# Summing part of the second layer's gather early, inside attention group 3, with results parked in DRAM and added back at the end

A Trainium2 kernel in raw Bass, reviewed for correctness before it was run.

## The reference

~~~python
import numpy as np
import jax
import jax.numpy as jnp
def _softmax(x, axis=-1):
    return jax.nn.softmax(x, axis=axis)
def _gelu(x):
    return jax.nn.gelu(x, approximate=True)
def _silu(x):
    return jax.nn.silu(x)
def _sigmoid(x):
    return jax.nn.sigmoid(x)
def _layernorm(x, axis=-1, eps=1e-05):
    m = jnp.mean(x, axis=axis, keepdims=True)
    v = jnp.var(x, axis=axis, keepdims=True)
    return (x - m) / jnp.sqrt(v + eps)
def _scatter_add(tgt, idx, src, axis=0):
    return tgt.at[idx].add(src)
def _segment_sum(src, seg, n):
    return jax.ops.segment_sum(src, seg, n)
kernel_name = 'mk_adj_preln_d2_adj_r2_8cb5dd'
def setup_inputs(seed: int=0):
    np.random.seed(seed)
    _w = jnp.asarray
    def _rec_inputs():
        import jax
        import jax.numpy as jnp
        _gk = jax.random.key(seed)
        x = -9.806e-05 + 1 * jax.random.normal(jax.random.fold_in(_gk, 1), (4096, 64), jnp.float32)
        _a = jax.random.bernoulli(jax.random.fold_in(_gk, 2), 0.00390625, (4096, 4096))
        _a = jnp.logical_or(_a, jnp.swapaxes(_a, -1, -2))
        _a = jnp.logical_or(_a, jnp.eye(4096, dtype=bool))
        adj = _a.astype(jnp.int32)
        return (x, adj)
    x, adj = _rec_inputs()
    def _L0_gnn_setup():
        import jax, jax.numpy as jnp
        import numpy as np
        ALPHA = 0.2
        NEG_BIG = -9000000000000000.0
        key = jax.random.key(seed)
        k1, k2, k3, k4, k5 = jax.random.split(key, 5)
        N, M, F_in, F_out = (4096, 4096, 64, 64)
        item_embs = jax.random.normal(k1, (N, F_in), dtype=jnp.float32)
        entity_embs = jax.random.normal(k2, (M, F_in), dtype=jnp.float32)
        adj = jax.random.randint(k3, (N, M), 0, 2, dtype=jnp.int32)
        W = jax.random.normal(k4, (F_in, F_out), dtype=jnp.float32)
        a = jax.random.normal(k5, (2 * F_out, 1), dtype=jnp.float32)
        return {'item_embs': item_embs, 'entity_embs': entity_embs, 'adj': adj, 'W': W, 'a': a}
    _L0_gnn_all = _L0_gnn_setup()
    _L0_gnn_in = {k: v for k, v in _L0_gnn_all.items() if k in ('entity_embs', 'W', 'a')}
    del _L0_gnn_all
    def _L1_gnn_setup():
        import jax, jax.numpy as jnp
        import numpy as np
        N = 8192
        D = 64
        key = jax.random.key(seed)
        k1, k2, k3 = jax.random.split(key, 3)
        x = jax.random.normal(k1, (N, D), dtype=jnp.float32)
        adj_mat = jax.random.randint(k2, (N, N), 0, 2, dtype=jnp.int32)
        U = jax.random.normal(k3, (D, D), dtype=jnp.float32)
        return {'x': x, 'adj_mat': adj_mat, 'U': U}
    _L1_gnn_all = _L1_gnn_setup()
    _L1_gnn_in = {k: v for k, v in _L1_gnn_all.items() if k in ('U',)}
    del _L1_gnn_all
    return {'x': x, 'adj': adj, 'L0_gnn_entity_embs': _L0_gnn_in['entity_embs'], 'L0_gnn_W': _L0_gnn_in['W'], 'L0_gnn_a': _L0_gnn_in['a'], 'L1_gnn_U': _L1_gnn_in['U']}
def reference(x, adj, L0_gnn_entity_embs, L0_gnn_W, L0_gnn_a, L1_gnn_U):
    import jax
    import jax.numpy as jnp
    def _L0_gnn_ref(item_embs, entity_embs, adj, W, a):
        import jax, jax.numpy as jnp
        import numpy as np
        ALPHA = 0.2
        NEG_BIG = -9000000000000000.0
        F_out = W.shape[1]
        Wh = item_embs @ W
        We = entity_embs @ W
        a1 = a[:F_out, 0]
        a2 = a[F_out:, 0]
        scores = (Wh @ a1)[:, None] + (We @ a2)[None, :]
        e = jnp.where(scores > 0, scores, ALPHA * scores)
        e = jnp.where(adj > 0, e, NEG_BIG)
        attention = jax.nn.softmax(e, axis=1)
        entity_emb_weighted = attention @ entity_embs
        h_prime = entity_emb_weighted + item_embs
        return jax.nn.elu(h_prime)
    def _L1_gnn_ref(x, adj_mat, U):
        import jax, jax.numpy as jnp
        import numpy as np
        N = 8192
        D = 64
        a = adj_mat.astype(x.dtype)
        deg = a.sum(axis=0)
        agg = jnp.einsum('ji,jd->id', a, x)
        out = jax.nn.relu(agg @ U.T / deg[:, None])
        return out
    h = jnp.maximum(_layernorm(x, axis=-1), 0.0)
    x = x + _L0_gnn_ref(h, L0_gnn_entity_embs, adj, L0_gnn_W, L0_gnn_a)
    h = jnp.maximum(_layernorm(x, axis=-1), 0.0)
    x = x + _L1_gnn_ref(h, adj, L1_gnn_U)
    return x
_drawn_inputs = setup_inputs
def setup_inputs(seed=0):
    import zlib
    import numpy as np
    out = dict(_drawn_inputs(seed))
    spreads = {}
    factors = {}
    for name, (base, spread) in spreads.items():
        noise = np.random.default_rng([zlib.crc32(name.encode()), seed]).standard_normal(out[name].shape)
        drawn = base * np.exp(spread * noise) if base else spread * noise
        out[name] = jnp.asarray(drawn.astype(out[name].dtype))
    for name, factor in factors.items():
        out[name] = (out[name] * factor).astype(out[name].dtype)
    return out
~~~

## The kernel before

This version passed the check below.

Parts that the change does not touch are left out, as marked.

~~~python
from contextlib import ExitStack
import numpy as np
import concourse.bass as bass
from concourse import mybir
def graph_layers_kernel(nc: bass.Bass, x, adj, V, W, a, U, out):
    fp32, fp16, bf16, fp8 = mybir.dt.float32, mybir.dt.float16, mybir.dt.bfloat16, mybir.dt.float8e4
    uint8 = mybir.dt.uint8
    ALU = mybir.AluOpType
    ACT = mybir.ActivationFunctionType
    AX = mybir.AxisListType
    P = 128
    N, D = x.shape
    M = V.shape[0]
    NC = M // P
    R = 125
    NB = 33
    SHORT, LONG = 29, 4
    EDGE = SHORT * (R - 1)
    SLOPE = 0.2
    EPS = 1e-5
    H2SCALE = 4096.0
    BIG = float(2 ** 26)
    ROUND = 1.5 * 2 ** 23 * 8
    HALF = M // 2
    SLACK = 2.0 ** -10
    ONE = 56.0
    FOUR_ONES = float(np.array([0x38383838], dtype=np.uint32).view(np.float32)[0])
    ONES_FIRST = 5
    E_SLOTS, Q_SLOTS, BI_SLOTS = 3, 2, 2
    G = 4
    NG = NC // G
    PARTS = 4
    def first_row(b):
        return b * (R - 1) if b <= SHORT else EDGE + (b - SHORT) * R
    def rows_of(b):
        return R - 1 if b < SHORT else R
    GROUPS = [(0, 3), (3, 9)] + [(9 + 8 * i, 17 + 8 * i) for i in range(3)]
    NI = len(GROUPS)
    TILES = [(i, c) for i in range(NI) for c in range(NC)]
    DVE_TILES = [(29, 31),
# ... lines 41 to 44 left out
    ON_ACT = [c not in DVE_TILES[i] for i, c in TILES]
    GUARD_TILES = [(7, 8, 9, 10, 13, 15, 15, 16, 16, 19, 20, 21),
# ... lines 47 to 49 left out
    WHEN = {
# ... lines 51 to 77 left out
        'copy_u': (5, None, None, None, None),
        'turn_s': (13, 13, 7, 10, None),
        'copy_s': (15, 7, 18, 12, None),
    }
    MASK_COLUMNS = (64, 64, 64, 64, 64)
    LAST = NI - 1
    E_COLUMNS = 64
    ACROSS = 384
    OUTS = [(3 * i, 3 * i + 3) for i in range(10)] + [(30, 32)]
    EARLY = 24
    PART_A = 6
    TINY = 1e-30
    T_ON_ACT, T_ON_DVE = (0, 2, 4, 5, 6, 7), (1, 3)
    LN_PARTS = [(0, 1), (1, 9), (9, 17), (17, 25), (25, 33)]
    v_view = V.rearrange("(c p) d -> p c d", p=P)
    x_short = bass.AP(tensor=x.tensor, offset=x.offset, ap=[[D, P], [(R - 1) * D, SHORT], [1, D]])
    ctx = ExitStack()
    with ctx:
        def sb(name, shape, dt=fp32):
            return ctx.enter_context(nc.sbuf_tensor(name, shape, dt))
        def ps(name, shape):
            return ctx.enter_context(nc.psum_tensor(name, shape, fp32))
        def sem(name):
            return ctx.enter_context(nc.semaphore(name))
# ... lines 102 to 138 left out
        u_squares, u_inverse, u_norm = (columns[0:D, k:k + 1] for k in range(3))
        t_low, t_slack, shift_one = (columns[0:1, k:k + 1] for k in range(3, 6))
        t_min, shift = columns[:, 6:7], columns[:, 7:8]
        adj_bytes = adj_sb[:, :, :].rearrange("p b m -> p (b m)").bitcast(uint8).rearrange("p (b m) -> p b m", m=M)
        adj_words = adj_sb[:, :, :].rearrange("p b m -> p (b m)").bitcast(fp32).rearrange("p (b m) -> p b m", m=M // 4)
        a_rows = [arena[:, 3, :], second_row[:, :]]
        t_halves = scratch[:, 704:736].bitcast(bf16)
        t_hi, t_lo = t_halves[:, 0:NC], t_halves[:, NC:2 * NC]
        junk = scratch[:, 0:512].bitcast(uint8)
        s_dram = nc.dram_tensor("s_dram", (NI, 8 * R), fp32, kind="Internal").ap()
        x1_dram = nc.dram_tensor("x1_dram", (N, D), fp32, kind="Internal").ap()
        x1_chunks = x1_dram.rearrange("(c p) d -> p c d", p=P)
        v_wa = arena[:, :, :].rearrange("p s c -> p (s c)")[:, 0:M // 2].rearrange("p (c d) -> p c d", d=D)
        wa_rep = scratch[0:D, 0:2 * P].rearrange("p (h c) -> p h c", h=2)
        g_sb = g_all[:, :, 0:D]
        h2 = g_all[:, :, :].rearrange("p b d -> p (b d)").bitcast(fp16).rearrange("p (b d) -> p b d", d=2 * D + 2)
        a_all = buf_a[0:D, 0:2, :]
        w_times_a = buf_a[0:D, 2:4, :]
        w_sb = buf_a[0:D, 4, :]
# ... lines 158 to 197 left out
        sum2_done, mean2_done, cen2_done, sq2_done = sem("sum2_done"), sem("mean2_done"), sem("cen2_done"), sem("sq2_done")
        squares2_summed, var2_done, rstd2_done = sem("squares2_summed"), sem("var2_done"), sem("rstd2_done")
        h2_done, hi_done, lo_done = sem("h2_done"), sem("hi_done"), sem("lo_done")
        h2_turned, h2_turned_copied, h2_multiplied, h2_copied = (sem("h2_turned"), sem("h2_turned_copied"),
                                                                 sem("h2_multiplied"), sem("h2_copied"))
        u_squared, u_summed, u_bounded, u_inverted = sem("u_squared"), sem("u_summed"), sem("u_bounded"), sem("u_inverted")
        u_scaled, ones_made = sem("u_scaled"), sem("ones_made")
        gathered, rdeg_done, halves_added, scaled = sem("gathered"), sem("rdeg_done"), sem("halves_added"), sem("scaled")
        widened, fin_done = sem("widened"), sem("fin_done")
        x1_stored, x1_early, x1_late = sem("x1_stored"), sem("x1_early"), sem("x1_late")
        block = ctx.enter_context(nc.Block())
        def att(i):
            nb = GROUPS[i][1] - GROUPS[i][0]
            n_banks, in_bank = (2, nb // 2) if nb > 4 else (1, nb)
            return w[:, i % 2 * 2:i % 2 * 2 + n_banks, 0:in_bank * (D + 1)].rearrange("p h (k d) -> p h k d", d=D + 1)
        def turned_at(i):
            return w[:, i % 2 * 2, :]
        def product_at(i):
            return w[:, i % 2 * 2 + 1, :]
        def across(i):
            return (product_at(i - 2) if i >= 2 else z1)[:, ACROSS:ACROSS + R]
        def first_rows():
            return w[:, 3, 0:(GROUPS[0][1] - GROUPS[0][0]) * R]
        def wide(col, n, d=D):
            return col.unsqueeze(2).to_broadcast([R, n, d])
        def part(tensor, nb):
            return tensor[:, :, 0:nb // 2 * R] if nb > 4 else tensor[:, 0, 0:nb * R]
        def place(nb, k):
# ... lines 226 to 249 left out
            return WHEN[what][i] == c
        def guards_at(i, c):
            if i + 1 >= NI:
                return []
            first, last = GROUPS[i + 1]
            pieces = [(b, h) for b in range(first, last) for h in range(2)]
            return [piece for piece, tile in zip(pieces, GUARD_TILES[i]) if tile == c]
        def out_bank(o):
            return banks[(0, 1, 2, 3, 4, 5, 6, 7)[o % 8]]
        def sums(o):
            c0, c1 = OUTS[o]
            return out_bank(o)[:, 0:(c1 - c0) * (2 * D + 1)].rearrange("p (k d) -> p k d", d=2 * D + 1)
        @block.sync
        def _(sp):
            def load_v(i):
                chunks = slice(i * NC // PARTS, (i + 1) * NC // PARTS)
                sp.dma_start(v_sb[:, chunks, 0:D], v_view[:, chunks, :]).then_inc(v_in[i], 16)
            sp.dma_start(w_sb, W[:, :]).then_inc(wa_in, 16)
            load_v(1)
            load_v(3)
            sp.dma_start(x_sb[:, 0:SHORT, :], x_short).then_inc(x_in, 16)
            sp.dma_start(x_sb[0:R, SHORT:NB, :], x[EDGE:N, :].rearrange("(k p) d -> p k d", p=R)).then_inc(x_in, 16)
            for h in range(2):
                sp.dma_start(u_sb[:, h * D:(h + 1) * D], U[:, :]).then_inc(u_in, 16)
            for i in range(1, NI):
                b0, b1 = GROUPS[i]
                width = (b1 - b0) * R
                sp.wait_ge(s_copied, i)
                sp.dma_start(s_dram[i, 0:width].rearrange("(k p) -> k p", p=R), s_rows[0:b1 - b0, :]).then_inc(s_stored, 16)
                sp.wait_ge(s_stored, 16 * i)
                if i >= 2:
                    sp.wait_ge(summed, sums_to(NC * (i - 1)))
                    sp.wait_ge(relued, relus_to(NC * (i - 1)))
                sp.dma_start(a_rows[i % 2][:, 0:width], s_dram[i:i + 1, 0:width].to_broadcast([P, width])).then_inc(a_loaded, 16)
                sp.wait_ge(halves_copied, i)
                if i >= BI_SLOTS:
                    sp.wait_ge(masked, NC * (i - BI_SLOTS + 1))
                for h in range(2):
                    sp.dma_start(bi[126 + h:127 + h, i % BI_SLOTS, 0:b1 - b0, :],
                                 half_rows[h * (b1 - b0):(h + 1) * (b1 - b0), :]).then_inc(bi_loaded, 16)
            def store_x1(b0, b1):
                rows = rows_of(b0)
                to = x1_dram[first_row(b0):first_row(b0) + (b1 - b0) * rows, :].rearrange("(k p) d -> p k d", p=rows)
                sp.dma_start(to, x_sb[0:rows, b0:b1, :]).then_inc(x1_stored, 16)
            for i in range(NI - 1):
                sp.wait_ge(mean2_done, i + 1)
                store_x1(*GROUPS[i])
            sp.wait_ge(weighed, NC * NI)
            sp.wait_ge(x1_stored, 16 * (NI - 1))
            sp.dma_start(v_sb[:, 0:EARLY, 0:D], x1_chunks[:, 0:EARLY, :]).then_inc(x1_early, 16)
            sp.wait_ge(mean2_done, NI)
            store_x1(GROUPS[-1][0], SHORT)
            store_x1(SHORT, NB)
            sp.wait_ge(x1_stored, 16 * (NI + 1))
            sp.dma_start(v_sb[:, EARLY:NC, 0:D], x1_chunks[:, EARLY:NC, :]).then_inc(x1_late, 16)
            for o, (c0, c1) in enumerate(OUTS):
                to = out[c0 * P:c1 * P, :].rearrange("(c p) d -> p c d", p=P)
                sp.wait_ge(fin_done, o + 1)
                sp.dma_start(to, v_sb[:, c0:c1, 0:D]).then_inc(out_stored, 16)
            sp.wait_ge(out_stored, 16 * len(OUTS))
        @block.gpsimd
        def _(pool):
# ... lines 312 to 325 left out
            def load(b):
                pool.wait_ge(ones_set, b + 1)
                nc.gpsimd.dma_start(adj_sb[0:R, b, :], adj[first_row(b):first_row(b) + R, :]).then_inc(adj_in[b], 16)
            nc.gpsimd.memset(ident[:, :], 0.0).then_inc(consts, 1)
            pool.wait_ge(consts, 1)
# ... lines 331 to 377 left out
            def base(i):
                b0, b1 = GROUPS[i]
                nb = b1 - b0
                pool.wait_ge(r1_ready, i + 1)
                pool.wait_ge(h1_weighted, i + 1)
                pool.wait_ge(rstd1_done, min(i + 2, NI))
# ... lines 384 to 392 left out
            def close_sum(i):
                b0, b1 = GROUPS[i]
                pool.wait_ge(g_done, min(i + 2, NI))
                if i == NI - 1:
                    pool.wait_ge(lo_done, i)
                pool.wait_ge(hp_done, i + 1)
                nc.gpsimd.tensor_tensor(buf_a[0:R, 0:b1 - b0, :], buf_a[0:R, 0:b1 - b0, :], g_sb[0:R, b0:b1, :], ALU.add)\
                    .then_inc(hpg_done, 1)
# ... lines 401 to 430 left out
            pool.wait_ge(u_bounded, 1)
            pool.wait_ge(ones_made, 1)
            nc.gpsimd.tensor_tensor(u_inverse[:, :], u_squares[:, :], minus_half[0:D, 0:1], ALU.pow).then_inc(u_inverted, 1)
            power(1)
# ... lines 435 to 461 left out
        def _(act):
            act.dma_start(a_all.rearrange("p h d -> p (h d)"), a.rearrange("m o -> (m o)").partition_broadcast(D))\
                .then_inc(wa_in, 16)
            for i in (0, 2):
                chunks = slice(i * NC // PARTS, (i + 1) * NC // PARTS)
                act.dma_start(v_sb[:, chunks, 0:D], v_view[:, chunks, :]).then_inc(v_in[i], 16)
            act.wait_ge(wa_summed, 1)
            for h in range(2):
                nc.scalar.activation(wa_rep[:, h, :], wa_sb[:, h:h + 1].to_broadcast([D, P]), ACT.Copy)\
                    .then_inc(wa_repeated, 1)
            def square1(i):
                b0, b1 = GROUPS[i]
                act.wait_ge(centred, i + 1)
                if i >= 1:
                    act.wait_ge(squares_summed, i)
                if i == 0:
                    act.wait_ge(wa_rows, 1)
                if i == 1:
                    act.wait_ge(s_done, 1)
                if i >= 2:
                    act.wait_ge(s_done, i)
                if i >= 3:
                    act.wait_ge(h2_multiplied, i - 2)
                nc.scalar.activation(squares(i), g_sb[0:R, b0:b1, :], ACT.Square).then_inc(squared, 1)
            act.wait_ge(wa_rows, 1)
            for h in range(2):
                nc.scalar.activation(wa_row[:, h, :], w[:, 0, h * D:(h + 1) * D], ACT.Copy, scale=(SLOPE - 1.0, 1.0)[h])\
                    .then_inc(wa_rows_copied, 1)
            act.wait_ge(t_summed, PARTS)
            nc.scalar.activation(b_col[:, :], t_col[:, :], ACT.Copy, scale=1.0 - SLOPE).then_inc(t_scaled, 1)
            nc.scalar.activation(t02[:, :], t_col[:, :], ACT.Copy, scale=SLOPE).then_inc(t_scaled, 1)
            nc.scalar.activation(minus_b[:, :], t_col[:, :], ACT.Copy, scale=SLOPE - 1.0).then_inc(t_scaled, 1)
            square1(0)
            for g in T_ON_ACT:
                act.wait_ge(shift_done, 1)
                act.wait_ge(t_made, g + 1)
                nc.scalar.activation(t_row[:, g * 512:(g + 1) * 512], banks[g], ACT.Identity, bias=shift[:, 0:1])\
                    .then_inc(t_copied_act, 1)
            def copy_shifts():
                nb = GROUPS[0][1] - GROUPS[0][0]
                act.wait_ge(shifts_turned, 1)
                nc.scalar.activation(bi[96:P, 0, 0:nb, :].rearrange("p b c -> p (b c)"), first_rows()[96:P], ACT.Copy)\
                    .then_inc(bi_made, 1)
            def copy_halves(i):
                nb = GROUPS[i][1] - GROUPS[i][0]
                act.wait_ge(halves_turned, i)
                if i >= 2:
                    act.wait_ge(bi_loaded, 32 * (i - 1))
                nc.scalar.activation(half_rows[0:2 * nb, :], across(i)[32:32 + 2 * nb], ACT.Copy).then_inc(halves_copied, 1)
            def copy_rows():
                nb = GROUPS[0][1] - GROUPS[0][0]
                act.wait_ge(a_made, 1)
                nc.scalar.activation(a_part(0, nb), first_rows(), ACT.Copy).then_inc(a_copied, 1)
            def exp_hp(i):
                nb = GROUPS[i][1] - GROUPS[i][0]
                act.wait_ge(hpg_done, i + 1)
                act.wait_ge(g_done, min(i + 2, NI))
                act.wait_ge(s_done, min(i + 3, NI))
                nc.scalar.activation(buf_b[0:R, 0:nb, :], buf_a[0:R, 0:nb, :], ACT.Exp).then_inc(ex_done, 1)
            def square2(i):
                nb = GROUPS[i][1] - GROUPS[i][0]
                act.wait_ge(cen2_done, i + 1)
                nc.scalar.activation(buf_b[0:R, 0:nb, :], buf_a[0:R, 0:nb, :], ACT.Square).then_inc(sq2_done, 1)
            def copy_turned(i):
                nb = GROUPS[i][1] - GROUPS[i][0]
                act.wait_ge(h2_turned, i + 1)
                both = nb // 2 * R
                if nb % 2:
                    nc.scalar.activation(h_t[0:D, both:both + R], turned_at(i)[0:D, both:both + R], ACT.Copy)
                nc.scalar.activation(h_t[:, 0:both], turned_at(i)[:, 0:both], ACT.Copy).then_inc(h2_turned_copied, 1)
            def high(i):
                b0, b1 = GROUPS[i]
                product = product_at(i)[0:R, 0:(b1 - b0) * D].rearrange("p (b d) -> p b d", d=D)
                act.wait_ge(h2_multiplied, i + 1)
                nc.scalar.activation(h2[0:R, b0:b1, 0:D], product, ACT.Copy).then_inc(hi_done, 1)
                nc.scalar.activation(buf_a[0:R, 0:b1 - b0, :], product, ACT.Copy).then_inc(h2_copied, 1)
            def exponentials(n, nb, c):
                if ON_ACT[n]:
                    act.wait_ge(masked, n + 1)
                    nc.scalar.activation(e_part(n, nb), part(q[n % Q_SLOTS], nb), ACT.Exp, bias=t_col[:, c:c + 1])\
                        .then_inc(exped, 1)
                    return
                act.wait_ge(summed, sums_to(n + 1))
                nc.scalar.activation(e_part(n, nb), e_part(n, nb), ACT.Exp, bias=t02[:, c:c + 1])\
                    .then_inc(exped, 1)
            def relu(n):
                i, c = TILES[n]
                nb = GROUPS[i][1] - GROUPS[i][0]
                if n >= Q_SLOTS and ON_ACT[n - Q_SLOTS]:
                    act.wait_ge(exped, n - Q_SLOTS + 1)
                if n < Q_SLOTS:
                    act.wait_ge(r1_ready, 1)
                if c == min(k for k in range(NC) if k not in DVE_TILES[i]):
                    wait_for_row(act, i)
                nc.scalar.activation(part(q[n % Q_SLOTS], nb), a_part(i, nb), ACT.Relu, bias=minus_b[:, c:c + 1]).then_inc(relued, 1)
            copy_rows()
# ... lines 558 to 561 left out
            for n, (i, c) in enumerate(TILES):
# ... lines 563 to 572 left out
                if i == 0:
                    if at('squared_0', i, c):
                        square1(1)
                    if at('copy_u', i, c):
                        act.wait_ge(u_turned, 1)
                        for h in range(2):
                            nc.scalar.activation(uu[h * D:(h + 1) * D, h * D:(h + 1) * D], z1[h * D:(h + 1) * D, 0:D], ACT.Copy)\
                                .then_inc(u_copied, 1)
                        nc.scalar.activation(u_scale[:, :], z1[:, D:2 * D], ACT.Copy, scale=1.0 / H2SCALE).then_inc(u_copied, 1)
                if i + 2 < NI:
                    if at('squared', i, c):
                        square1(i + 2)
                if i + 1 < NI:
                    if at('copy_r', i, c):
                        copy_halves(i + 1)
                if n + 2 < len(TILES) and ON_ACT[n + 2]:
                    relu(n + 2)
            exp_hp(NI - 1)
            square2(NI - 1)
            copy_turned(NI - 1)
            high(NI - 1)
        @block.vector
        def _(dve):
            nc.vector.memset(turn[:, 0:3, 29:30], -BIG).then_inc(consts_dve, 1)
            nc.vector.memset(bi[96:P, :, :, :], -BIG).then_inc(consts_dve, 1)
# ... lines 598 to 600 left out
            dve.wait_ge(wa_product, 1)
            nc.vector.tensor_reduce(wa_sb[:, :], w_times_a, AX.X, ALU.add).then_inc(wa_summed, 1)
            dve.wait_ge(consts, 2)
            nc.vector.tensor_scalar(turn[0:R, 0:3, 0:29], ident[0:R, 96:R].unsqueeze(1).to_broadcast([R, 3, 29]), BIG, None, ALU.mult)\
# ... lines 605 to 609 left out
            def centre(i):
                b0, b1 = GROUPS[i]
                mean, part_x = stat_a[0:R, b0:b1], x_sb[0:R, b0:b1, :]
                nc.vector.tensor_reduce(mean, part_x, AX.X, ALU.add).then_inc(sum1_done, 1)
                dve.wait_ge(sum1_done, i + 1)
                nc.vector.tensor_scalar(mean, mean, 1.0 / D, None, ALU.mult).then_inc(mean1_done, 1)
                dve.wait_ge(mean1_done, i + 1)
                nc.vector.tensor_tensor(g_sb[0:R, b0:b1, :], part_x, wide(mean, b1 - b0), ALU.subtract).then_inc(centred, 1)
            def variance(i):
# ... lines 619 to 623 left out
                dve.wait_ge(squares_summed, i + 1)
                nc.vector.tensor_scalar(var, var, 1.0 / D, EPS, ALU.mult, ALU.add).then_inc(var1_done, 1)
            def scale(i):
                b0, b1 = GROUPS[i]
# ... lines 628 to 637 left out
            def sum_t(k):
# ... lines 639 to 641 left out
                else:
                    dve.wait_ge(v_weighted_pool, k // 2 + 1)
                nc.vector.tensor_reduce(t_col[:, chunks], v_wa[:, chunks, :], AX.X, ALU.add).then_inc(t_summed, 1)
            nc.vector.tensor_copy(ident16[:, :], ident[:, :]).then_inc(consts_dve, 1)
            weighted(1)
# ... lines 647 to 665 left out
            dve.wait_ge(shift_made, 1)
            nc.vector.tensor_scalar(shift[:, :], z1[:, 0:1], 1.0, None, ALU.add).then_inc(shift_done, 1)
            variance(0)
            dve.wait_ge(shift_done, 1)
# ... lines 670 to 673 left out
            def guard(b, h):
                half = slice(h * HALF, (h + 1) * HALF)
                if b == 0 and h == 0:
                    dve.wait_ge(t_copied_act, 2)
                    dve.wait_ge(t_copied_dve, len(T_ON_DVE))
                if b == 0 and h == 1:
                    dve.wait_ge(t_copied_act, len(T_ON_ACT))
                order = b * 2 + h
                if order >= 1:
# ... lines 683 to 688 left out
            def sum_s(i):
                b0, b1 = GROUPS[i]
                dve.wait_ge(h1_weighted, i + 1)
                weighted_h = (buf_a if i == 0 else buf_b)[0:R, 0:b1 - b0, :]
                nc.vector.tensor_reduce(s08[0:R, b0:b1], weighted_h, AX.X, ALU.add).then_inc(s_done, 1)
            def copy_s(i):
                nb = GROUPS[i][1] - GROUPS[i][0]
# ... lines 696 to 731 left out
            def normalise(i):
# ... lines 733 to 744 left out
                nc.vector.tensor_tensor(buf_a[0:R, 0:nb, :].rearrange("p (h k) d -> p h k d", h=banks_of), att(i)[0:R, :, :, 0:D],
                                        rden8[0:R, 0:nb].rearrange(by_bank, h=banks_of).unsqueeze(3)
                                        .to_broadcast([R, banks_of, nb // banks_of, D]), ALU.mult).then_inc(hp_done, 1)
            def elu(i):
                b0, b1 = GROUPS[i]
# ... lines 750 to 752 left out
                nc.vector.scalar_tensor_tensor(out=part_x, in0=buf_a[0:R, 0:nb, :], scalar=0.0, in1=part_x,
                                               op0=ALU.max, op1=ALU.add).then_inc(pos_done, 1)
            def elu_below(i):
                b0, b1 = GROUPS[i]
# ... lines 757 to 760 left out
                nc.vector.scalar_tensor_tensor(out=part_x, in0=buf_b[0:R, 0:nb, :], scalar=1.0, in1=part_x,
                                               op0=ALU.min, op1=ALU.add).then_inc(x1_done, 1)
                dve.wait_ge(x1_done, i + 1)
                nc.vector.tensor_reduce(stat_b[0:R, b0:b1], part_x, AX.X, ALU.add).then_inc(sum2_done, 1)
                dve.wait_ge(sum2_done, i + 1)
                nc.vector.tensor_scalar(stat_a[0:R, b0:b1], stat_b[0:R, b0:b1], 1.0 / D, None, ALU.mult).then_inc(mean2_done, 1)
            def spread(i):
                b0, b1 = GROUPS[i]
                var = stat_b[0:R, b0:b1]
                dve.wait_ge(sq2_done, i + 1)
                nc.vector.tensor_reduce(var, buf_b[0:R, 0:b1 - b0, :], AX.X, ALU.add).then_inc(squares2_summed, 1)
                dve.wait_ge(squares2_summed, i + 1)
                nc.vector.tensor_scalar(var, var, H2SCALE ** -2 / D, EPS * H2SCALE ** -2, ALU.mult, ALU.add).then_inc(var2_done, 1)
            def scale2(i):
                b0, b1 = GROUPS[i]
# ... lines 776 to 787 left out
            for n, (i, c) in enumerate(TILES):
# ... lines 789 to 803 left out
                if i == 0:
                    if at('square_u', i, c):
                        dve.wait_ge(u_in, 32)
                        nc.vector.tensor_tensor(u_times_u, u_sb[:, 0:D], u_sb[:, 0:D], ALU.mult).then_inc(u_squared, 1)
                        dve.wait_ge(u_squared, 1)
                        nc.vector.tensor_reduce(u_squares[:, :], u_times_u, AX.X, ALU.add).then_inc(u_summed, 1)
                        dve.wait_ge(u_summed, 1)
                        nc.vector.tensor_scalar(u_squares[:, :], u_squares[:, :], TINY, None, ALU.max).then_inc(u_bounded, 1)
# ... lines 812 to 843 left out
            scale2(NI - 1)
            dve.wait_ge(lo_done, NI)
            dve.wait_ge(u_copied, 3)
            for o, (c0, c1) in enumerate(OUTS):
                n_out = c1 - c0
                mine = buf_a[:, o % 2 * 4:o % 2 * 4 + n_out, :]
                dve.wait_ge(gathered, o + 1)
                if o >= 1:
                    dve.wait_ge(scaled, o)
                nc.vector.reciprocal(rdeg[:, 0:n_out].unsqueeze(2), sums(o)[:, :, 2 * D:2 * D + 1]).then_inc(rdeg_done, 1)
                if o >= 2:
                    dve.wait_ge(fin_done, o - 1)
                nc.vector.tensor_reduce(mine, sums(o)[:, :, 0:2 * D].rearrange("p k (h d) -> p k d h", h=2), AX.X, ALU.add)\
                    .then_inc(halves_added, 1)
                dve.wait_ge(halves_added, o + 1)
                dve.wait_ge(rdeg_done, o + 1)
                nc.vector.scalar_tensor_tensor(out=mine, in0=mine, scalar=0.0, in1=rdeg[:, 0:n_out].unsqueeze(2).to_broadcast([P, n_out, D]),
                                               op0=ALU.max, op1=ALU.mult).then_inc(scaled, 1)
                dve.wait_ge(scaled, o + 1)
# ... lines 863 to 869 left out
                nc.vector.scalar_tensor_tensor(out=v_sb[:, c0:c1, 0:D], in0=mine, scalar=-1.0, in1=v_sb[:, c0:c1, 0:D],
                                               op0=ALU.add, op1=ALU.add).then_inc(fin_done, 1)
        @block.tensor
        def _(pe):
            def turn_over(out_ap, in_ap, rows):
                return nc.tensor.transpose(out_ap, in_ap, ident[0:rows, 0:rows])
            pe.wait_ge(consts, 6)
            pe.wait_ge(wa_repeated, 2)
            for h in range(2):
                last = nc.tensor.matmul(w[:, 0, h * D:(h + 1) * D], wa_rep[:, h, :], ident[0:D, 0:D], start=True, stop=True)
            last.then_inc(wa_rows, 1)
            pe.wait_ge(t_summed, 1)
            for k in range(8):
# ... lines 883 to 887 left out
            for g in range(NG):
                if g == 2:
                    pe.wait_ge(shift_one_done, 1)
                    nc.tensor.matmul(z1[:, 0:1], mean_w[0:1, :], shift_one[:, :], start=True, stop=True).then_inc(shift_made, 1)
                if g == 6:
                    pe.wait_ge(wa_rows_copied, 2)
                if g >= 6:
                    pe.wait_ge(shift_done, 1)
                for c in range(g * G, g * G + G):
                    to = banks[g][:, c % G * P:(c % G + 1) * P]
                    nc.tensor.matmul(to, t_hi[:, c:c + 1].to_broadcast([P, P]), ident16[:, :], start=(c % G == 0), stop=False)
                    last = nc.tensor.matmul(to, t_lo[:, c:c + 1].to_broadcast([P, P]), ident16[:, :], start=False,
                                            stop=(c % G == G - 1))
                last.then_inc(t_made, 1)
            def mean_v(k):
                if k == 0:
# ... lines 904 to 906 left out
                if k == 3:
                    last.then_inc(v_summed, 1)
            def turn_u():
                pe.wait_ge(u_scaled, 2)
# ... lines 911 to 913 left out
            def turn_shifts():
                pe.wait_ge(r1_ready, 1)
                pe.wait_ge(a_copied, 1)
                nb = GROUPS[0][1] - GROUPS[0][0]
                for k in range(nb):
                    last = nc.tensor.matmul(first_rows()[96:P, k * R:(k + 1) * R], turn[0:R, k, :], ident16[0:R, 0:R],
                                            start=True, stop=True)
                last.then_inc(shifts_turned, 1)
            def turn_halves(i):
                nb = GROUPS[i][1] - GROUPS[i][0]
                pe.wait_ge(r1_ready, i + 1)
                if i >= 2:
                    pe.wait_ge(h2_copied, i - 1)
# ... lines 927 to 930 left out
            def turn_s(i):
# ... lines 932 to 935 left out
                nc.tensor.matmul(across(i)[0:b1 - b0], s08[0:R, b0:b1], ident[0:R, 0:R], start=True, stop=True)\
                    .then_inc(s_turned, 1)
            def rows():
                b0, b1 = GROUPS[0]
                pe.wait_ge(s_done, 1)
                pe.wait_ge(t_copied_act, len(T_ON_ACT))
                pe.wait_ge(t_copied_dve, len(T_ON_DVE))
                for k in range(b1 - b0):
                    last = nc.tensor.matmul(first_rows()[:, k * R:(k + 1) * R], s08[0:R, b0 + k:b0 + k + 1].to_broadcast([R, P]),
                                            ident[0:R, 0:R], start=True, stop=True)
                last.then_inc(a_made, 1)
            def mask(n, i, c):
                b0, b1 = GROUPS[i]
# ... lines 949 to 962 left out
                for k in range(nb):
# ... lines 964 to 970 left out
                    if again and closes:
                        for e in range(0, P, width):
                            weights = adj_sb[:, b0 + k, c * P + e:c * P + e + width]
                            last = nc.tensor.matmul(q[n % Q_SLOTS][e:e + width, bank, in_bank * R:4 * R], weights,
                                                    bi[:, i % BI_SLOTS, k, :], start=False, stop=True)
                last.then_inc(masked, 1)
            def attend(n, i, c):
                nb = GROUPS[i][1] - GROUPS[i][0]
                in_bank = nb // 2 if nb > 4 else nb
                e = e_slot(n, nb)
                pe.wait_ge(exped, n + 1)
                if c == 0 and i == 1:
                    pe.wait_ge(vmean_done, 1)
                if c == 0 and i >= 2:
                    pe.wait_ge(h2_copied, i - 1)
                    pe.wait_ge(halves_copied, i)
                for k in range(nb):
                    bank, place_in = k // in_bank, k % in_bank
                    for e0 in range(0, R, E_COLUMNS):
                        e1 = min(e0 + E_COLUMNS, R)
                        last = nc.tensor.matmul(att(i)[e0:e1, bank, place_in, :], e[:, k * R + e0:k * R + e1], v_sb[:, c, :],
                                                start=(c == 0 and place_in == 0), stop=(c == NC - 1 and place_in == in_bank - 1))
                last.then_inc(weighed, 1)
            def turn_h2(i):
                nb = GROUPS[i][1] - GROUPS[i][0]
                pe.wait_ge(h2_done, i + 1)
                both = nb // 2
                if nb % 2:
                    turn_over(turned_at(i)[0:D, both * R:(both + 1) * R], buf_a[0:R, 2 * both, :], R)
                for k in range(both):
                    last = turn_over(turned_at(i)[:, k * R:(k + 1) * R], buf_a[0:R, 2 * k:2 * k + 2, :].rearrange("p b d -> p (b d)"), R)
                last.then_inc(h2_turned, 1)
            def times_u(i):
                nb = GROUPS[i][1] - GROUPS[i][0]
                pe.wait_ge(h2_turned_copied, i + 1)
                pe.wait_ge(s_copied, min(i + 2, NI - 1))
                both = nb // 2
                if i == 0:
                    pe.wait_ge(u_copied, 3)
                if nb % 2:
                    nc.tensor.matmul(product_at(i)[0:R, both * P:both * P + D], h_t[0:D, both * R:(both + 1) * R], uu[0:D, 0:D],
                                     start=True, stop=True)
                for k in range(both):
                    last = nc.tensor.matmul(product_at(i)[0:R, k * P:(k + 1) * P], h_t[:, k * R:(k + 1) * R], uu[:, :], start=True, stop=True)
                last.then_inc(h2_multiplied, 1)
            rows()
            for k in range(4):
                mean_v(k)
            turn_shifts()
            for n, (i, c) in enumerate(TILES):
                mask(n, i, c)
                if n >= 2:
                    attend(n - 2, *TILES[n - 2])
                if at('turn_h2', i, c):
                    turn_h2(i - 1)
                if at('times_u', i, c):
                    times_u(i - 1)
                if i == 0:
                    if at('turn_u', i, c):
                        turn_u()
                if i + 1 < NI:
                    if at('turn_s', i, c):
                        turn_s(i + 1)
# ... lines 1034 to 1037 left out
            def gather(o, first, last_one):
                c0, c1 = OUTS[o]
                if o >= 8:
                    pe.wait_ge(fin_done, o - 7)
                for c in range(c0, c1):
                    for b in range(first, last_one):
                        rows = rows_of(b)
                        done = nc.tensor.matmul(out_bank(o)[:, (c - c0) * (2 * D + 1):(c - c0 + 1) * (2 * D + 1)],
                                                adj_sb[0:rows, b, c * P:(c + 1) * P], h2[0:rows, b, 0:2 * D + 1],
                                                start=(b == 0 and c == c0), stop=(b == NB - 1 and c == c1 - 1))
                if last_one == NB:
                    done.then_inc(gathered, 1)
            late = GROUPS[-1][0]
            pe.wait_ge(exped, len(TILES))
            pe.wait_ge(lo_done, NI - 1)
            pe.wait_ge(ones_made, 1)
            for o in (0, 1, 2, 3):
                gather(o, 0, late)
            turn_h2(NI - 1)
            gather(4, 0, late)
            times_u(NI - 1)
            gather(5, 0, late)
            pe.wait_ge(lo_done, NI)
            for o in range(PART_A):
                gather(o, late, NB)
            for o in range(PART_A, len(OUTS)):
                gather(o, 0, NB)
_INS = ['x', 'adj', 'L0_gnn_entity_embs', 'L0_gnn_W', 'L0_gnn_a', 'L1_gnn_U']
_OUTS = [((4096, 64), 'float32')]
def kernel(**inputs):
    import numpy as _np
    import concourse.bacc as _bacc
    from concourse import mybir as _mybir
    from concourse.bass_utils import run_bass_kernel_spmd as _run
    nc = _bacc.Bacc("TRN2", target_bir_lowering=False, num_devices=1)
    arrays, args = {}, []
    for name in _INS:
        a = _np.ascontiguousarray(inputs[name])
        arrays[f"in_{name}_dram"] = a
        args.append(nc.dram_tensor(f"in_{name}_dram", a.shape, _mybir.dt.from_np(a.dtype), kind="ExternalInput").ap())
    for i, (shape, dtype) in enumerate(_OUTS):
        dt = _mybir.dt.from_np(_np.dtype(dtype))
        args.append(nc.dram_tensor(f"out_{i}_dram", shape, dt, kind="ExternalOutput").ap())
# ... lines 1081 to 1084 left out
~~~

## The change

The second layer's gather runs as a long PE tail after attention. This version moves blocks 0 to 8 of output groups 4 to 10 into the tiles of attention group 3, where the PE has slack, using the PSUM bank freed when group 2 is normalised. ScalarE copies each finished partial sum into a stage over dead `x_sb` columns, and the sync queue saves it to DRAM. Once the guards no longer need `t_row`, all partial sums are loaded there, and VectorE adds them to the shortened gathers.

~~~diff
--- before.py
+++ after.py
@@ -83,8 +83,13 @@
     LAST = NI - 1
     E_COLUMNS = 64
     ACROSS = 384
     OUTS = [(3 * i, 3 * i + 3) for i in range(10)] + [(30, 32)]
+    AHEAD = (4, 5, 6, 7, 8, 9, 10)
+    AHEAD_IN, AHEAD_BLOCKS = 3, 9
+    AHEAD_TILES = (3, 4, 5, 7, 8, 9, 11, 12, 13, 15, 16, 17, 19, 20, 21, 23, 24, 25, 27, 28)
+    AHEAD_COPIES = (6, 10, 14, 18, 22, 26, 28)
+    SAVES = (2, 4, 1)
     EARLY = 24
     PART_A = 6
     TINY = 1e-30
     T_ON_ACT, T_ON_DVE = (0, 2, 4, 5, 6, 7), (1, 3)
@@ -144,8 +149,11 @@
         a_rows = [arena[:, 3, :], second_row[:, :]]
         t_halves = scratch[:, 704:736].bitcast(bf16)
         t_hi, t_lo = t_halves[:, 0:NC], t_halves[:, NC:2 * NC]
         junk = scratch[:, 0:512].bitcast(uint8)
+        saved = t_row[:, 0:len(AHEAD) * 3 * (2 * D + 1)]
+        stage = x_sb[:, :, :].rearrange("p b d -> p (b d)")[:, 0:3 * (2 * D + 1)]
+        saved_dram = nc.dram_tensor("saved_dram", (P, len(AHEAD) * 3 * (2 * D + 1)), fp32, kind="Internal").ap()
         s_dram = nc.dram_tensor("s_dram", (NI, 8 * R), fp32, kind="Internal").ap()
         x1_dram = nc.dram_tensor("x1_dram", (N, D), fp32, kind="Internal").ap()
         x1_chunks = x1_dram.rearrange("(c p) d -> p c d", p=P)
         v_wa = arena[:, :, :].rearrange("p s c -> p (s c)")[:, 0:M // 2].rearrange("p (c d) -> p c d", d=D)
@@ -203,16 +211,18 @@
         u_squared, u_summed, u_bounded, u_inverted = sem("u_squared"), sem("u_summed"), sem("u_bounded"), sem("u_inverted")
         u_scaled, ones_made = sem("u_scaled"), sem("ones_made")
         gathered, rdeg_done, halves_added, scaled = sem("gathered"), sem("rdeg_done"), sem("halves_added"), sem("scaled")
         widened, fin_done = sem("widened"), sem("fin_done")
+        part_summed, part_copied, part_saved = sem("part_summed"), sem("part_copied"), sem("part_saved")
+        part_loaded, part_added = sem("part_loaded"), sem("part_added")
         x1_stored, x1_early, x1_late = sem("x1_stored"), sem("x1_early"), sem("x1_late")
         block = ctx.enter_context(nc.Block())
         def att(i):
             nb = GROUPS[i][1] - GROUPS[i][0]
             n_banks, in_bank = (2, nb // 2) if nb > 4 else (1, nb)
             return w[:, i % 2 * 2:i % 2 * 2 + n_banks, 0:in_bank * (D + 1)].rearrange("p h (k d) -> p h k d", d=D + 1)
         def turned_at(i):
-            return w[:, i % 2 * 2, :]
+            return w[:, i % 2 * 2 + (i == AHEAD_IN - 1), :]
         def product_at(i):
             return w[:, i % 2 * 2 + 1, :]
         def across(i):
             return (product_at(i - 2) if i >= 2 else z1)[:, ACROSS:ACROSS + R]
@@ -255,11 +265,21 @@
             pieces = [(b, h) for b in range(first, last) for h in range(2)]
             return [piece for piece, tile in zip(pieces, GUARD_TILES[i]) if tile == c]
         def out_bank(o):
             return banks[(0, 1, 2, 3, 4, 5, 6, 7)[o % 8]]
+        def ahead_bank():
+            return w[:, (AHEAD_IN - 1) % 2 * 2, :]
+        def fresh_sums(o):
+            c0, c1 = OUTS[o]
+            return out_bank(o)[:, 0:(c1 - c0) * (2 * D + 1)]
         def sums(o):
+            return (saved_sums(o) if o in AHEAD else fresh_sums(o)).rearrange("p (k d) -> p k d", d=2 * D + 1)
+        def saved_sums(o):
             c0, c1 = OUTS[o]
-            return out_bank(o)[:, 0:(c1 - c0) * (2 * D + 1)].rearrange("p (k d) -> p k d", d=2 * D + 1)
+            first = AHEAD.index(o) * 3 * (2 * D + 1)
+            return saved[:, first:first + (c1 - c0) * (2 * D + 1)]
+        def blocks_ahead(o):
+            return AHEAD_BLOCKS if o in AHEAD else 0
         @block.sync
         def _(sp):
             def load_v(i):
                 chunks = slice(i * NC // PARTS, (i + 1) * NC // PARTS)
@@ -270,29 +290,46 @@
             sp.dma_start(x_sb[:, 0:SHORT, :], x_short).then_inc(x_in, 16)
             sp.dma_start(x_sb[0:R, SHORT:NB, :], x[EDGE:N, :].rearrange("(k p) d -> p k d", p=R)).then_inc(x_in, 16)
             for h in range(2):
                 sp.dma_start(u_sb[:, h * D:(h + 1) * D], U[:, :]).then_inc(u_in, 16)
+            def save(first, n):
+                for k in range(first, first + n):
+                    c0, c1 = OUTS[AHEAD[k]]
+                    sp.wait_ge(part_copied, k + 1)
+                    first = k * 3 * (2 * D + 1)
+                    sp.dma_start(saved_dram[:, first:first + (c1 - c0) * (2 * D + 1)], stage[:, 0:(c1 - c0) * (2 * D + 1)]).then_inc(part_saved, 16)
+            def store_x1(b0, b1):
+                rows = rows_of(b0)
+                to = x1_dram[first_row(b0):first_row(b0) + (b1 - b0) * rows, :].rearrange("(k p) d -> p k d", p=rows)
+                sp.dma_start(to, x_sb[0:rows, b0:b1, :]).then_inc(x1_stored, 16)
             for i in range(1, NI):
                 b0, b1 = GROUPS[i]
                 width = (b1 - b0) * R
+                if 2 <= i < NI - 1:
+                    sp.wait_ge(mean2_done, i - 1)
+                    store_x1(*GROUPS[i - 2])
+                if i == AHEAD_IN + 1:
+                    save(0, SAVES[0])
                 sp.wait_ge(s_copied, i)
                 sp.dma_start(s_dram[i, 0:width].rearrange("(k p) -> k p", p=R), s_rows[0:b1 - b0, :]).then_inc(s_stored, 16)
                 sp.wait_ge(s_stored, 16 * i)
                 if i >= 2:
                     sp.wait_ge(summed, sums_to(NC * (i - 1)))
                     sp.wait_ge(relued, relus_to(NC * (i - 1)))
                 sp.dma_start(a_rows[i % 2][:, 0:width], s_dram[i:i + 1, 0:width].to_broadcast([P, width])).then_inc(a_loaded, 16)
+                if i == AHEAD_IN + 1:
+                    save(SAVES[0], SAVES[1])
                 sp.wait_ge(halves_copied, i)
                 if i >= BI_SLOTS:
                     sp.wait_ge(masked, NC * (i - BI_SLOTS + 1))
                 for h in range(2):
                     sp.dma_start(bi[126 + h:127 + h, i % BI_SLOTS, 0:b1 - b0, :],
                                  half_rows[h * (b1 - b0):(h + 1) * (b1 - b0), :]).then_inc(bi_loaded, 16)
-            def store_x1(b0, b1):
-                rows = rows_of(b0)
-                to = x1_dram[first_row(b0):first_row(b0) + (b1 - b0) * rows, :].rearrange("(k p) d -> p k d", p=rows)
-                sp.dma_start(to, x_sb[0:rows, b0:b1, :]).then_inc(x1_stored, 16)
-            for i in range(NI - 1):
+            save(SAVES[0] + SAVES[1], SAVES[2])
+            sp.wait_ge(part_saved, 16 * len(AHEAD))
+            sp.wait_ge(r1_ready, NI)
+            sp.dma_start(saved, saved_dram).then_inc(part_loaded, 16)
+            for i in range(2, NI - 1):
                 sp.wait_ge(mean2_done, i + 1)
                 store_x1(*GROUPS[i])
             sp.wait_ge(weighed, NC * NI)
             sp.wait_ge(x1_stored, 16 * (NI - 1))
@@ -534,8 +571,18 @@
                 product = product_at(i)[0:R, 0:(b1 - b0) * D].rearrange("p (b d) -> p b d", d=D)
                 act.wait_ge(h2_multiplied, i + 1)
                 nc.scalar.activation(h2[0:R, b0:b1, 0:D], product, ACT.Copy).then_inc(hi_done, 1)
                 nc.scalar.activation(buf_a[0:R, 0:b1 - b0, :], product, ACT.Copy).then_inc(h2_copied, 1)
+            def copy_ahead(k):
+                c0, c1 = OUTS[AHEAD[k]]
+                act.wait_ge(part_summed, k + 1)
+                if k == 0:
+                    act.wait_ge(x1_stored, 32)
+                    act.wait_ge(cen2_done, 2)
+                else:
+                    act.wait_ge(part_saved, 16 * k)
+                nc.scalar.activation(stage[:, 0:(c1 - c0) * (2 * D + 1)], ahead_bank()[:, 0:(c1 - c0) * (2 * D + 1)], ACT.Copy)\
+                    .then_inc(part_copied, 1)
             def exponentials(n, nb, c):
                 if ON_ACT[n]:
                     act.wait_ge(masked, n + 1)
                     nc.scalar.activation(e_part(n, nb), part(q[n % Q_SLOTS], nb), ACT.Exp, bias=t_col[:, c:c + 1])\
@@ -584,8 +631,12 @@
                         square1(i + 2)
                 if i + 1 < NI:
                     if at('copy_r', i, c):
                         copy_halves(i + 1)
+                if i == AHEAD_IN:
+                    for k, tile in enumerate(AHEAD_COPIES):
+                        if tile == c:
+                            copy_ahead(k)
                 if n + 2 < len(TILES) and ON_ACT[n + 2]:
                     relu(n + 2)
             exp_hp(NI - 1)
             square2(NI - 1)
@@ -849,8 +900,13 @@
                 mine = buf_a[:, o % 2 * 4:o % 2 * 4 + n_out, :]
                 dve.wait_ge(gathered, o + 1)
                 if o >= 1:
                     dve.wait_ge(scaled, o)
+                if o in AHEAD:
+                    if o == AHEAD[0]:
+                        dve.wait_ge(part_loaded, 16)
+                    nc.vector.tensor_tensor(saved_sums(o), fresh_sums(o), saved_sums(o), ALU.add).then_inc(part_added, 1)
+                    dve.wait_ge(part_added, AHEAD.index(o) + 1)
                 nc.vector.reciprocal(rdeg[:, 0:n_out].unsqueeze(2), sums(o)[:, :, 2 * D:2 * D + 1]).then_inc(rdeg_done, 1)
                 if o >= 2:
                     dve.wait_ge(fin_done, o - 1)
                 nc.vector.tensor_reduce(mine, sums(o)[:, :, 0:2 * D].rearrange("p k (h d) -> p k d h", h=2), AX.X, ALU.add)\
@@ -983,8 +1039,10 @@
                     pe.wait_ge(vmean_done, 1)
                 if c == 0 and i >= 2:
                     pe.wait_ge(h2_copied, i - 1)
                     pe.wait_ge(halves_copied, i)
+                if c == 0 and i == AHEAD_IN + 1:
+                    pe.wait_ge(part_copied, len(AHEAD))
                 for k in range(nb):
                     bank, place_in = k // in_bank, k % in_bank
                     for e0 in range(0, R, E_COLUMNS):
                         e1 = min(e0 + E_COLUMNS, R)
@@ -993,8 +1051,10 @@
                 last.then_inc(weighed, 1)
             def turn_h2(i):
                 nb = GROUPS[i][1] - GROUPS[i][0]
                 pe.wait_ge(h2_done, i + 1)
+                if i == AHEAD_IN - 1:
+                    pe.wait_ge(s_copied, i + 2)
                 both = nb // 2
                 if nb % 2:
                     turn_over(turned_at(i)[0:D, both * R:(both + 1) * R], buf_a[0:R, 2 * both, :], R)
                 for k in range(both):
@@ -1012,16 +1072,37 @@
                                      start=True, stop=True)
                 for k in range(both):
                     last = nc.tensor.matmul(product_at(i)[0:R, k * P:(k + 1) * P], h_t[:, k * R:(k + 1) * R], uu[:, :], start=True, stop=True)
                 last.then_inc(h2_multiplied, 1)
+            chunks_ahead = [(k, c) for k, o in enumerate(AHEAD) for c in range(*OUTS[o])]
+            def sum_ahead(k, c):
+                c0, c1 = OUTS[AHEAD[k]]
+                if c == c0:
+                    if k == 0:
+                        pe.wait_ge(hp_done, AHEAD_IN)
+                        pe.wait_ge(lo_done, AHEAD_IN - 1)
+                        pe.wait_ge(ones_made, 1)
+                    else:
+                        pe.wait_ge(part_copied, k)
+                for b in range(AHEAD_BLOCKS):
+                    rows = rows_of(b)
+                    last = nc.tensor.matmul(ahead_bank()[:, (c - c0) * (2 * D + 1):(c - c0 + 1) * (2 * D + 1)],
+                                            adj_sb[0:rows, b, c * P:(c + 1) * P], h2[0:rows, b, 0:2 * D + 1],
+                                            start=(b == 0 and c == c0), stop=(b == AHEAD_BLOCKS - 1 and c == c1 - 1))
+                if c == c1 - 1:
+                    last.then_inc(part_summed, 1)
             rows()
             for k in range(4):
                 mean_v(k)
             turn_shifts()
             for n, (i, c) in enumerate(TILES):
                 mask(n, i, c)
                 if n >= 2:
                     attend(n - 2, *TILES[n - 2])
+                if i == AHEAD_IN:
+                    for tile, chunk in zip(AHEAD_TILES, chunks_ahead):
+                        if tile == c:
+                            sum_ahead(*chunk)
                 if at('turn_h2', i, c):
                     turn_h2(i - 1)
                 if at('times_u', i, c):
                     times_u(i - 1)
@@ -1043,26 +1124,26 @@
                     for b in range(first, last_one):
                         rows = rows_of(b)
                         done = nc.tensor.matmul(out_bank(o)[:, (c - c0) * (2 * D + 1):(c - c0 + 1) * (2 * D + 1)],
                                                 adj_sb[0:rows, b, c * P:(c + 1) * P], h2[0:rows, b, 0:2 * D + 1],
-                                                start=(b == 0 and c == c0), stop=(b == NB - 1 and c == c1 - 1))
+                                                start=(b == blocks_ahead(o) and c == c0), stop=(b == NB - 1 and c == c1 - 1))
                 if last_one == NB:
                     done.then_inc(gathered, 1)
             late = GROUPS[-1][0]
             pe.wait_ge(exped, len(TILES))
             pe.wait_ge(lo_done, NI - 1)
             pe.wait_ge(ones_made, 1)
             for o in (0, 1, 2, 3):
-                gather(o, 0, late)
+                gather(o, blocks_ahead(o), late)
             turn_h2(NI - 1)
-            gather(4, 0, late)
+            gather(4, blocks_ahead(4), late)
             times_u(NI - 1)
-            gather(5, 0, late)
+            gather(5, blocks_ahead(5), late)
             pe.wait_ge(lo_done, NI)
             for o in range(PART_A):
                 gather(o, late, NB)
             for o in range(PART_A, len(OUTS)):
-                gather(o, 0, NB)
+                gather(o, blocks_ahead(o), NB)
 _INS = ['x', 'adj', 'L0_gnn_entity_embs', 'L0_gnn_W', 'L0_gnn_a', 'L1_gnn_U']
 _OUTS = [((4096, 64), 'float32')]
 def kernel(**inputs):
     import numpy as _np
~~~

## The check

The check is the build for the chip, then a run in the instruction-level simulator with its race detector on. The run must end, and the outputs must be finite and agree with the reference within bounds. The ways it can end:

A. it passes
B. a data race: two accesses to the same memory (SBUF, PSUM or DRAM) that nothing orders, a PSUM bank conflict among them
C. a semaphore race: a wait that different increments can meet, or an increment or clear that is not ordered with a wait and can change what the wait sees
D. deadlock or hang: instructions wait on each other for ever, whether the build finds the cycle, the simulator stops, or the run times out
E. NaN or inf turns up in an output or on the way
F. wrong values: finite, but they differ from the reference by more than the check allows
G. a read of memory that was never written or still holds another tile's data, or an access out of bounds
H. the build refuses the kernel: no space, an operand or instruction that the hardware rules do not allow, or a check of the builder such as low-precision accumulation
I. the chip stops the program with an error

## The review, before the run

**PSUM bank 0 of `w` (`ahead_bank`).**
- Its last user is `att(2)`. `sum_ahead` waits for `hp_done` 3, which follows the normalise reads.
- Between partial sums the PE waits `part_copied, k`, so ScalarE never reads while the PE refills.
- `att(4)` reuses the bank behind `part_copied, len(AHEAD)`.
- `start` is set only at `b == 0 and c == c0`. The other chunks find clear bits and overwrite. No other matmul enters this bank during the spread-out accumulation. Safe.

**PSUM bank 1.**
- `turned_at(2)` now lies here and fills columns 0..499, which overlaps `across(4)` at 384..508.
- `turn_h2(2)` waits `s_copied` 4, so `copy_s(4)` has read first.
- `times_u` waits `h2_turned_copied`, `turn_halves(4)` waits `h2_copied` 3, and `att(4)` waits `halves_copied`. Safe as data.
- The new wait deadlocks if `turn_h2` sits at or before PE tile 10 of group 3, where `turn_s(4)` is issued. That entry is not shown. The h2 chain is long and `times_u(2)` already needed the same count, so a later tile is likely.

**Tile schedule.**
- Six groups of three chunks plus one of two make 20 chunks, and `AHEAD_TILES` has 20 entries.
- Copies at 6, 10, ..., 26 follow sums ending at 5, 9, ..., 25. The copy at 28 waits for PE tile 28, which waits for ScalarE work only up to iteration 26. No cycle.
- The first sum stalls PE tile 3 until normalise(2). That must come before VectorE needs mask 4 of the group; its placement is hidden but should be early.

**Sync queue.**
- `SAVES` = 2+4+1 = 7.
- `copy_ahead(3)` needs save 2, which follows `s_copied` 4 (VectorE tile 12, PE tile 10). `copy_ahead(6)` needs only 96, reached by save 5 before the `halves_copied` wait. No cycle.
- Stores of groups 0 and 1 moved into loop trips 2 and 3. Each `mean2_done` arrives in the preceding attention group.

**Semaphores.**
- Save k needs `part_copied` k+1, and that copy waited for `part_saved` 16k. Only one save is in flight, so counts are unambiguous.
- `x1_stored` 32 can only be stores 0 and 1, since store 2 follows `part_saved` 112. Later totals 64 and 96 still hold.

**Stage.** 387 columns cover `x_sb` blocks 0..6, all in groups 0 and 1. `x1_stored` 32 and `cen2_done` 2 cover the store and the centring read.

**`t_row`.** It is overwritten after `r1_ready` NI, when the last guards have used it. It must be fp32 for an uncast sync-queue DMA. Its allocation is hidden, but the default dtype and use suggest fp32.

**Final sums.** Starts move to `blocks_ahead(o)`, including groups 4 and 5, which gather in two parts. Each add has one PSUM input and is waited through `part_added`. The degree column is added too, and regrouping fp32 sums is harmless.

**Least trusted place.**
- `sp.dma_start(saved, saved_dram)` loads all 7·387 = 2709 columns. Group 10 is `(30, 32)`, so its save writes only 258 columns, 2322..2579. Columns 2580..2708 of `saved_dram` are never written.
- The load therefore reads 129 unwritten columns per partition, NaN if the simulator fills this tensor. `saved_sums(10)` ends at column 2580, so no arithmetic touches them and the output stays clean.
- The check fails here only if it objects to a DMA moving unwritten or NaN bytes. Slicing the load to 2580 columns would remove the doubt.

Orders and counts hold wherever they are visible. The remaining risk is that over-wide load and the hidden schedule entries.

Chances: A 0.49, B 0.05, C 0.02, D 0.08, E 0.16, F 0.02, G 0.16, H 0.01, I 0.01.

Forecast: A

## The result

The version produced NaN or inf.

~~~text
NonfiniteError: saved_dram has 16512 nan elements, 4.761904761904762%
~~~

## The repair

A later version passed the same check. Against the failing version:

~~~diff
--- before.py
+++ after.py
@@ -144,21 +144,21 @@
         u_squares, u_inverse, u_norm = (columns[0:D, k:k + 1] for k in range(3))
         t_low, t_slack, shift_one = (columns[0:1, k:k + 1] for k in range(3, 6))
         t_min, shift = columns[:, 6:7], columns[:, 7:8]
         adj_bytes = adj_sb[:, :, :].rearrange("p b m -> p (b m)").bitcast(uint8).rearrange("p (b m) -> p b m", m=M)
         adj_words = adj_sb[:, :, :].rearrange("p b m -> p (b m)").bitcast(fp32).rearrange("p (b m) -> p b m", m=M // 4)
         a_rows = [arena[:, 3, :], second_row[:, :]]
         t_halves = scratch[:, 704:736].bitcast(bf16)
         t_hi, t_lo = t_halves[:, 0:NC], t_halves[:, NC:2 * NC]
         junk = scratch[:, 0:512].bitcast(uint8)
-        saved = t_row[:, 0:len(AHEAD) * 3 * (2 * D + 1)]
+        saved = t_row[:, 0:sum(OUTS[o][1] - OUTS[o][0] for o in AHEAD) * (2 * D + 1)]
         stage = x_sb[:, :, :].rearrange("p b d -> p (b d)")[:, 0:3 * (2 * D + 1)]
-        saved_dram = nc.dram_tensor("saved_dram", (P, len(AHEAD) * 3 * (2 * D + 1)), fp32, kind="Internal").ap()
+        saved_dram = nc.dram_tensor("saved_dram", (P, sum(OUTS[o][1] - OUTS[o][0] for o in AHEAD) * (2 * D + 1)), fp32, kind="Internal").ap()
         s_dram = nc.dram_tensor("s_dram", (NI, 8 * R), fp32, kind="Internal").ap()
         x1_dram = nc.dram_tensor("x1_dram", (N, D), fp32, kind="Internal").ap()
         x1_chunks = x1_dram.rearrange("(c p) d -> p c d", p=P)
         v_wa = arena[:, :, :].rearrange("p s c -> p (s c)")[:, 0:M // 2].rearrange("p (c d) -> p c d", d=D)
         wa_rep = scratch[0:D, 0:2 * P].rearrange("p (h c) -> p h c", h=2)
         g_sb = g_all[:, :, 0:D]
         h2 = g_all[:, :, :].rearrange("p b d -> p (b d)").bitcast(fp16).rearrange("p (b d) -> p b d", d=2 * D + 2)
         a_all = buf_a[0:D, 0:2, :]
         w_times_a = buf_a[0:D, 2:4, :]
~~~

## Why

**The lines.** The scratch tensor and its SBUF view are both sized as if every group in `AHEAD` had three chunks: `len(AHEAD) * 3 * (2 * D + 1)` = 7 · 3 · 129 = 2709 columns. `OUTS` ends with `[(30, 32)]`, and `AHEAD` ends with group 10, so the last group has only two chunks.

**What is written.** `save` starts partial sum k at column `k * 3 * (2 * D + 1)` and writes `(c1 - c0) * (2 * D + 1)` columns.
- For k = 0..5 that is 387 columns each, filling 0..2321 without a gap.
- For k = 6 it is 258 columns, filling 2322..2579.
- Nothing shown writes columns 2580..2708 of `saved_dram`.

**What is read.** After all seven saves have completed, `sp.dma_start(saved, saved_dram).then_inc(part_loaded, 16)` moves the whole tensor. Its source includes the 129 unwritten columns on each of 128 rows. Memory never written holds NaN in the simulator.

**The message.** 128 · 129 = 16512, the count reported. 129 / 2709 = 1/21 = 4.7619…%, the share reported. The tail accounts for every NaN, so no computed partial sum that reached `saved_dram` was NaN.

**Why the load is the likely trigger.** `s_dram` also appears to have unwritten parts. It is `(NI, 8 * R)` = 1000 columns per row, and the visible loop starts at row 1. Group 1 has six blocks, so its store and its load both stop at `0:width` = 750. That code was already in the version that passed. An unwritten tail therefore seems harmless as long as nothing reads it. The message does not name the instruction, so this is inference; the full-width load is the only visible read of `saved_dram`.

**The repair.** Two lines change. Both `saved` and `saved_dram` are now sized by `sum(OUTS[o][1] - OUTS[o][0] for o in AHEAD) * (2 * D + 1)`. The chunk count is 6 · 3 + 2 = 20, giving 20 · 129 = 2580 columns.
- The offsets in `save` and `saved_sums` did not need to change. The short group comes last, so its slice ends exactly at 2580.
- The load line is unchanged, but every column it reads has now been written.
- The two sizes had to shrink together, because the load copies one whole region to the other.

This is a cure: the read of unwritten memory is gone, with no filler values written to hide it. Slicing the load to 2580 columns on both sides should do the same; not run.

**What played no part.** The repair leaves the PSUM sharing, the waits, the tile schedule and the order of the `store_x1` calls untouched, and the repaired version passed. None of them caused this failure.

The layout works only while the short group is last. If it stood elsewhere in `AHEAD`, the stride of 387 would leave a hole and the last slice would run past 2580.

## On a chip

By the code shown, the output would be unharmed on a chip: the stale DRAM bytes would land in `t_row` columns 2580..2708, while `saved_sums(10)` ends at 2580 and no visible line reads `t_row` beyond that after the load. On that reading only the checker objects; this rests on the code, with some lines left out, and no run on a chip is shown.

## The review in hindsight

The review found the cause and its exact size. It named `sp.dma_start(saved, saved_dram)`, columns 2580..2708 and 129 unwritten columns per partition, and suggested a 2580-column slice. It still forecast A, with 0.16 each on E and G.

What went wrong is the weight given to "The check fails here only if it objects to a DMA moving unwritten or NaN bytes." The sentence itself was right; it was left as an open condition and then weighed as if it would probably not apply. The reasoning leaned on "no arithmetic touches them and the output stays clean". By the code shown that holds for the result, but ending E also covers NaN "on the way", and the error names NaN in an intermediate DRAM tensor.

The code offered a contrast. The older round trip through `s_dram` uses `0:width` on both the store and the load, so it never reads a column it did not write. The new round trip was the only visible one whose load was wider than its stores. With the unwritten columns counted and no line closing the doubt, a failure (E or G) deserved the forecast, and a simulator that fills unwritten memory with NaN points to E.

## What to carry to other kernels

When data takes a round trip through a DRAM scratch tensor, add up the columns stored over all trips and compare the sum with the columns loaded. A short last group makes a size of the form count × full width too large. A bulk load that moves unwritten columns can fail the simulator's finiteness check even if no arithmetic reads them. Size the scratch, its view and the load from the sum of the real widths, and check that the offsets pack the slices into that size with no hole and no overrun.
